# A change to a kernel

A Trainium2 kernel in raw Bass. Each change is traced through the code before it is run; then its result is given, and at the end why.

## The inputs

From the reference program:

~~~python
kernel_name = 'mk_adj_resnorm_d4_adj_256_a24c0c'
~~~

The reference program's inputs, by name, type and shape:

~~~text
x: float32 [4096, 256]
adj: int32 [4096, 4096]
L0_gnn_W: float32 [4, 256, 64]
L0_gnn_a: float32 [4, 128, 1]
L1_gnn_W: float32 [256, 256]
L1_gnn_a1: float32 [64]
L1_gnn_a2: float32 [64]
L2_gnn_W: float32 [256, 256]
L2_gnn_a_src: float32 [256, 1]
L2_gnn_a_dst: float32 [256, 1]
L2_gnn_W_bcdt: float32 [256, 384]
L2_gnn_b_bcdt: float32 [384]
L2_gnn_abp_w: float32 [128, 256]
L2_gnn_abp_b: float32 [256]
L2_gnn_cp_w: float32 [128, 1]
L2_gnn_cp_b: float32 [1]
L2_gnn_W_hz: float32 [256, 1024]
L2_gnn_b_hz: float32 [1024]
L2_gnn_out_w: float32 [512, 256]
L2_gnn_out_b: float32 [256]
L2_gnn_fe1_w: float32 [256, 512]
L2_gnn_fe1_b: float32 [512]
L2_gnn_fe_ln_g: float32 [512]
L2_gnn_fe_ln_b: float32 [512]
L2_gnn_fe2_w: float32 [512, 256]
L2_gnn_fe2_b: float32 [256]
L2_gnn_A: float32 [128]
L2_gnn_D: float32 [1]
L2_gnn_g1_w: float32 [512, 512]
L2_gnn_g1_b: float32 [512]
L2_gnn_g_ln_g: float32 [512]
L2_gnn_g_ln_b: float32 [512]
L2_gnn_g2_w: float32 [512, 256]
L2_gnn_g2_b: float32 [256]
L2_gnn_ln_g: float32 [256]
L2_gnn_ln_b: float32 [256]
L3_gnn_W: float32 [256, 256]
L3_gnn_b: float32 [256]
L3_gnn_a: float32 [256, 1]
~~~

## The kernel

This version passes the check below. Parts that the changes do not touch are left out, as marked.

~~~python
import itertools
from contextlib import ExitStack
import concourse.bass as bass
from concourse import mybir
ds = bass.ds
ALU = mybir.AluOpType
ACT = mybir.ActivationFunctionType
AX = mybir.AxisListType
RMAX = bass.bass_isa.ReduceOp.max
F32 = mybir.dt.float32
BF16 = mybir.dt.bfloat16
FP8 = mybir.dt.float8e4
U8 = mybir.dt.uint8
U32 = mybir.dt.uint32
I32 = mybir.dt.int32
P = 128
N = 4096
F = 256
T = N // P
QT = 4
QUADS = T // QT
H = 4
D = F // H
C = D + 1
PARTS = 3
KW = PARTS * C
KP = 200
GT = 4
GI = GT * P
NG = N // GI
BITS = 8
Q = T // BITS
# ... lines 33 to 35 left out
SLOPES = (0.01, 0.2, 0.2)
EPS = 1e-5
CHUNK = 8
FIRST_CHUNKS = T // CHUNK
UNITS = NG * BITS
UNITS_AHEAD = 2
ROW_AT, KEYS_AT = 3, 2
# ... lines 43 to 50 left out
CREDIT = 2
BY_POOL = range(10, 14)
NORMS = {1: 0, 2: 1, 4: 2}
TURN = {0: 0, 1: 1, 3: 2}
# ... lines 55 to 58 left out
VALUES_MADE = [max(VALUES_ORDER.index(j) for j in range(k + 1)) + 1 for k in range(BITS)]
# ... lines 60 to 81 left out
AHEAD = 3
# ... lines 83 to 91 left out
def kind_step(l):
    return KP if l < 3 else KW
def values_before(l):
    return sum((H - 1) * NG for m in TURN if m < l)
def first_values_before(l):
    return sum(2 * FIRST_CHUNKS for m in TURN if m < l)
B2 = 1.0 - SLOPES[2]
DOWN = 2.0 ** -30
ROW_CAP = 90.0
VW = F + 1
SLOTS = 16
# ... lines 103 to 108 stand in the diff
def relu_slot(m):
    return released(m - DEPTH) + 1 if m >= DEPTH else -1
# ... lines 111 to 114 left out
        self.sem, self.start, self.local, self.base = sem, 0, 0, 0
# ... lines 116 to 127 left out
def gnn_kernel(nc, A, out, last_layer=3):
    with ExitStack() as ctx:
        def sb(name, shape, dt=F32):
            return ctx.enter_context(nc.sbuf_tensor(name, shape, dt))
        def sem(name):
            return ctx.enter_context(nc.semaphore(name))
# ... lines 134 to 137 left out
        values = sb("values", [P, 2, T, 2 * KP], BF16)
# ... lines 139 to 144 left out
        srow = sb("srow", [P, 2, GI])
        arena = sb("arena", [P, T * F])
# ... lines 147 to 149 left out
        scores = sb("scores", [P, 2 * H, T])
        kscores = sb("kscores", [P, H, T])
        kpass = sb("kpass", [P, 2, T])
        emul = sb("emul", [P, 2, H, T])
        cmul = sb("cmul", [P, 2, H, T])
        zrow = sb("zrow", [P, 3, H, T])
        smax = sb("smax", [P, 2, H])
        srcT = sb("srcT", [P, P])
        sums = sb("sums", [P, 2, GT, 2, C])
        quot = sb("quot", [P, 3, GT, C])
        vtmp_pool = sb("vtmp_pool", [P, 2, CHUNK, C])
        ones_row = sums[0:1, 0, :, :, :].rearrange("p t k c -> p (t k c)")[:, 0:P]
        prod = zrow[:, :, :, :].rearrange("p a h t -> p (a h t)")[:, 0:F]
        lnst2 = sb("lnst", [P, 2, QT, 16])
        lnst = lnst2[:, 0]
        exponents = sb("exponents", [P, 1 + GT])
# ... lines 166 to 171 stand in the diff
        packed_bytes = packed[:, :, :].bitcast(U8)
        vroom = values[:, :, :, :].rearrange("p s t c -> p (s t c)").bitcast(F32)
# ... lines 174 to 180 stand in the diff
                self.view, self.at = view, 0
            def take(self, *shape):
# ... lines 183 to 242 left out
        bank = [ctx.enter_context(nc.psum_tensor(f"bank{i}", [P, 512], F32)) for i in range(8)]
# ... lines 244 to 257 left out
        s_packed = sem("packed_stored")
# ... lines 259 to 275 left out
        s_expone = sem("second_exps_made")
        s_h = sem("h_made")
# ... lines 278 to 281 left out
        s_src = sem("src_transposed")
        s_srcst = sem("src_stored")
# ... lines 284 to 289 stand in the diff
        s_emul = sem("layer3_weights_made")
        s_vfirst = sem("dve_values_made")
        s_vbig, s_vcast, s_vrest = sem("values_multiplied"), sem("values_cast"), sem("values_rest")
# ... lines 293 to 308 left out
        E.row_ps, E.shifted = sem("e_row_in_psum"), sem("e_row_shifted")
        E.rowexp, E.row = sem("e_row_exp"), sem("e_row_squared")
        E.cols, E.edge, E.relu, E.w = (sem(n) for n in ("e_columns_ready", "e_edge_made", "e_relu_made", "e_w_made"))
        E.slice, E.bank, E.raw = sem("e_slice_multiplied"), sem("e_bank_done"), sem("e_bank_copied")
# ... lines 313 to 316 left out
        E.whT, E.top, E.exp, E.bdt, E.ba, E.baT, E.hsT = (sem("e_made_" + n) for n in (
# ... lines 318 to 331 left out
        def _(sp):
# ... lines 333 to 346 left out
            def score_rows(l):
# ... lines 348 to 364 left out
                first = 1
                if l == 0:
                    for at in range(1, len(FRONT) - 1):
                        p, g = FRONT[at + 1]
                        sp.wait_ge(s_above, at * BITS)
# ... lines 370 to 375 stand in the diff
            def e_matrices():
                sp.wait_ge(s_packed, T + CREDIT)
                bcdt = A["L2_gnn_W_bcdt"].rearrange("(k p) f -> p k f", p=P)
                sp.dma_start(m_bdtc[:, :, 0:SD], bcdt[:, :, 0:SD]).then_inc(E.weights, 16)
                sp.dma_start(m_bdtc[:, :, SD:2 * SD], bcdt[:, :, 2 * SD:3 * SD]).then_inc(E.weights, 16)
                for name, m in (("fe1_w", m_fe1), ("W_hz", m_hz), ("fe2_w", m_fe2), ("out_w", m_out),
                                ("g1_w", m_g1)):
                    sp.dma_start(m, A[f"L2_gnn_{name}"].rearrange("(k p) f -> p k f", p=P)).then_inc(E.weights, 16)
                sp.dma_start(m_abp, A["L2_gnn_abp_w"]).then_inc(E.weights, 16)
            def e_rows():
                sp.wait_ge(s_unit, (H + H - 1) * UNITS + CREDIT)
# ... lines 387 to 402 left out
            for i in range(X_PIECES):
                if i == 1:
                    sp.wait_ge(s_w, 16 * 2)
# ... lines 406 to 413 stand in the diff
                    sp.wait_ge(s_h, T * 3 + 1)
                    load_weights(3)
                if l == 1:
                    e_rows()
                if l == 2:
                    sp.wait_ge(s_exps, 3)
# ... lines 420 to 426 left out
            with sp.Fori(0, QUADS - 1) as q:
                sp.wait_ge(s_xmade, q * QT + (T * NORMS[4] + QT))
                sp.dma_start(out[ds(q * (QT * P), QT * P), :].rearrange("(t p) f -> p t f", p=P),
                             x[:, ds(q * QT, QT), :]).then_inc(s_out, 16)
# ... lines 431 to 433 left out
            sp.wait_ge(s_out, 16 * (QUADS - 1 + QT))
# ... lines 435 to 437 left out
        def value_parts(eng, chain, vtmp, l, kind, j0, n, p, slot):
            big, rest = vtmp[:, 0, 0:n, :], vtmp[:, 1, 0:n, :]
            factor, hd = (emul[:, kind, p:p + 1], p) if l < 3 else (emul[:, 0, 1:2], 2 * p + kind)
            e = factor[:, :, ds(j0, n)].rearrange("p a n -> p n a")
            k0 = kind * kind_step(l)
            part = [values[:, slot, ds(j0, n), k0 + i * C:k0 + (i + 1) * C] for i in range(PARTS)]
            eng.tensor_copy(big[:, :, D:C], e)
            eng.tensor_tensor(big[:, :, 0:D], h[:, ds(j0, n), hd * D:(hd + 1) * D],
                              e.to_broadcast([P, n, D]), ALU.mult).then_inc(chain.sem, 1)
            eng.wait_ge(chain.sem, chain.next())
            eng.nop(nofuse=True)
            eng.tensor_copy(part[0], big).then_inc(chain.sem, 1)
            eng.wait_ge(chain.sem, chain.next())
            eng.nop(nofuse=True)
            eng.tensor_tensor(rest, big, part[0], ALU.subtract).then_inc(chain.sem, 1)
            eng.wait_ge(chain.sem, chain.next())
            eng.nop(nofuse=True)
            eng.tensor_copy(part[1], rest).then_inc(chain.sem, 1)
            eng.wait_ge(chain.sem, chain.next())
            eng.nop(nofuse=True)
            return eng.tensor_tensor(part[2], rest, part[1], ALU.subtract)
        VALUE_LINKS = 4
        edge_last = arena[:, 0:BITS * Q * WORDS].bitcast(U32).rearrange("p (k q w) -> p k q w", k=BITS, q=Q)
        def first_tiles(l, u):
            out = []
            for kind, vtmp in enumerate((vtmp_dve, vtmp_pool)):
                j = slice(u * CHUNK, (u + 1) * CHUNK)
                factor, hd = (emul[:, kind, 0:1, j], 0) if l < 3 else (emul[:, 0, 1:2, j], kind)
                k0 = kind * kind_step(l)
# ... lines 467 to 472 stand in the diff
            pool.memset(exponents[:, 1:1 + GT], -1.0)
            for i, signal in enumerate((s_quot, s_quot)):
                pool.memset(credits[:, 12 + i:13 + i], 0.0).then_inc(signal, 1)
            pool.memset(ident[:, :], 0.0).then_inc(s_pool, 1)
            pool.wait_ge(s_pool, chain.next())
            pool.affine_select(out=ident[:, :], in_=ident[:, :], compare_op=ALU.not_equal, fill=1.0,
# ... lines 479 to 487 left out
            def load_adj(t):
                if t - STAGED in UNFOLDED:
                    pool.wait_ge(s_packmm, t - STAGED + 1 + CREDIT)
# ... lines 491 to 550 left out
            def values_of(l, p, g, vtmp=vtmp_pool):
                for kind in range(2):
                    made = value_parts(pool, chain, vtmp, l, kind, g * GT, GT, p, p % 2)
# ... lines 554 to 556 left out
            def front():
                values = {0: (0, 3), 1: (1, 2), 2: (4, 5), 3: (6, 7)}
                load_adj(PACKED_FIRST + STAGED - 1)
                for at in range(len(FRONT)):
                    vtmp = vtmp_pool if at else quot
# ... lines 562 to 577 left out
                    if at == 0:
                        pool.wait_ge(s_vfirst, first_values_before(0) + 2 * FIRST_CHUNKS)
                        pool.wait_ge(s_rowexp, 1)
                def third(v):
                    pool.wait_ge(s_unit, (len(FRONT) - 1) * BITS + v + 1 + CREDIT)
# ... lines 583 to 594 left out
                third(7)
                quotient(0, 1, 7, 1)
# ... lines 597 to 610 stand in the diff
                links = 3 if l < 3 else 2
                per_group = VALUE_LINKS * 2 + links
# ... lines 613 to 616 left out
                else:
                    pool.wait_ge(s_vfirst, first_values_before(l) + 2 * FIRST_CHUNKS)
                for p in range(2 if l == 0 else 0, PASSES[l] - (l == 3)):
# ... lines 620 to 626 left out
                    pool.wait_ge(s_unit, p * UNITS + (CREDIT + TURN[l] * H * UNITS))
# ... lines 628 to 673 left out
            def dense2():
# ... lines 675 to 735 left out
                for n in BY_POOL:
                    pool.wait_ge(E.l_h, n + 1)
                    pool.wait_ge(E.l_score, n - 1)
                    pool.tensor_tensor(low3[n % 2], h[:, n * ET:(n + 1) * ET, :],
                                       bvec[:, :].unsqueeze(1).to_broadcast([P, ET, F]), ALU.add).then_inc(E.l_inpool, 1)
# ... lines 741 to 754 left out
        def _(act):
            def copy_xT_half(l, q, half):
                act.wait_ge(s_xtps, q * 2 + (l * 2 * QUADS + half + 2))
                act.activation(xT[q % 2][:, 2 * half:2 * half + 2].rearrange("p t k n -> p (t k n)"), bank[half][:, :],
                               ACT.Copy).then_inc(s_xt, 1)
            def copy_last_scores(l):
# ... lines 761 to 768 stand in the diff
                    last = act.activation(h[:, q * QT + i, :], bank[2 + i][:, 0:F], ACT.Copy)
                    if q < QUADS - 1 or l == 2:
                        last = act.activation(scores[:, :, q * QT + i], bank[2 + i][:, F:F + 2 * H], ACT.Copy)
                    last.then_inc(s_h, 1)
                    if i % 2 == 1 and q + 1 < QUADS:
                        copy_xT_half(l, q + 1, i // 2)
            def elu_low(q):
                act.wait_ge(s_quot, H * NG - NG + CREDIT + q + 1)
                if q >= 3:
                    act.wait_ge(s_eluadd, q - 2)
                act.activation(ex[q % 3], h[:, q * QT:(q + 1) * QT, :], ACT.Relu, scale=-1.0).then_inc(s_elulow, 1)
            def elu_exp(q, low=True):
# ... lines 781 to 783 left out
                act.activation(ex[q % 3], ex[q % 3], ACT.Exp, scale=-1.0).then_inc(s_eluexp, 1)
            def copy_srcT(l):
                act.wait_ge(s_srcps, l + 1)
                act.activation(srcT[:, :], bank[4][:, 0:P], ACT.Copy).then_inc(s_src, 1)
# ... lines 788 to 794 stand in the diff
                    copy_srcT(l)
                    return
                if l == 2:
                    copy_srcT(2)
                act.wait_ge(s_shift, l + 1)
                if l == 2:
                    act.activation(b_col, emul[:, 0, 0, :], ACT.Exp)
                    act.activation(emul[:, 1, 0, :], emul[:, 0, 0, :], ACT.Exp, scale=SLOPES[2]).then_inc(s_exps, 1)
                else:
                    act.activation(emul[:, 0, 0, :], emul[:, 0, 0, :], ACT.Exp).then_inc(s_exps, 1)
            def copy_row(l):
                act.wait_ge(s_rowps, l + 1)
                act.activation(srow[:, 0, :], bank[7][:, :], ACT.Copy).then_inc(s_srow[0], 16)
            def above_ahead(l, n):
# ... lines 809 to 812 left out
                if q == 0:
                    act.wait_ge(s_sides, l * H * UNITS + k - 1 + CREDIT)
                for q in (q, q + 1):
                    last = act.activation(above[:, k % 2, q, :], srow[:, 0, :], ACT.Relu, scale=BIG,
                                          bias=kpass[:, 0, k * Q + q:k * Q + q + 1], saturate=False)
# ... lines 818 to 822 left out
            def store_packed(t, b):
                act.wait_ge(s_packmm, t + 1 + CREDIT)
# ... lines 825 to 836 stand in the diff
                if at is None:
                    sides, rows = gg * (2 * BITS) + (p * UNITS + par * BITS), gg * 16 + p * (NG // 2) * 16
                else:
                    sides, rows = at * BITS, at // 2 * 16
                def above_of(k, qs):
                    if qs[0] == 0:
                        act.wait_ge(s_sides, sides + (l * H * UNITS + k - 1 + CREDIT))
                        if not first:
                            act.nop(nofuse=True)
                    for q in qs:
                        last = act.activation(above[:, k % 2, q, :], srow[:, par, :], ACT.Relu, scale=BIG,
                                              bias=kpass[:, p % 2, k * Q + q:k * Q + q + 1], saturate=False)
# ... lines 849 to 852 left out
                if not first:
                    row_there()
                    act.nop(nofuse=True)
                    for k in range(BITS):
# ... lines 857 to 860 left out
                            elu_low(elu)
                        if elu is not None and k == 6:
# ... lines 863 to 868 stand in the diff
                        if at is not None:
                            stores_behind(at, k)
                    next(one)
                    if k >= UNITS_AHEAD:
                        above_of(k + 1, (0,))
                    next(one)
# ... lines 875 to 917 left out
            def relu(m):
# ... lines 919 to 925 left out
                act.activation(w2[:, m % DEPTH, :], srow[:, g % 2, :], ACT.Relu, scale=b_col[:, jt:jt + 1],
                               bias=c_neg[:, jt:jt + 1]).then_inc(E.relu, 1)
# ... lines 928 to 939 left out
            def dense2():
                act.wait_ge(E.ready, 1)
                def gates(i, b):
# ... lines 943 to 948 left out
                    act.activation(z_tanh[:, b % 2, :], ps[:, EI:2 * EI], ACT.Tanh, scale=0.5,
                                   bias=c_hz_half[:, b:b + 1]).then_inc(E.z, 1)
                def linear(half, ps, gain, shift, lin, tanh, made):
                    for b in (2 * half, 2 * half + 1):
                        src = ps[:, (b % 2) * EI:(b % 2 + 1) * EI]
                        act.activation(lin[:, b, :], src, ACT.Identity, scale=gain[:, b:b + 1],
                                       bias=shift[:, b:b + 1])
                        last = act.activation(tanh[:, b, :], src, ACT.Tanh, scale=gain[:, b:b + 1],
                                              bias=shift[:, b:b + 1])
# ... lines 958 to 1000 left out
                for i in range(EG):
                    old, j, g = 2 <= i, i - 2, i // 2
                    for slot in range(SLOTS):
# ... lines 1004 to 1013 left out
                        if slot == 4:
                            for t in range(ET):
                                act.wait_ge(E.top, i * ET + t + 1)
                                act.activation(dt_exp[:, t, :], bdt[:, t, SD:2 * SD], ACT.Exp,
                                               bias=top_dt[:, t:t + 1], accum_out=sum_dt[:, t:t + 1])\
# ... lines 1019 to 1118 left out
        def _(pe):
            def x_across(l, q, half):
                if l == 0 and half == 0 and q % (QUADS // X_PIECES) == 0:
                    pe.wait_ge(s_x[q // (QUADS // X_PIECES)], 16)
                for i in (2 * half, 2 * half + 1):
                    if l > 0:
                        pe.wait_ge(s_xmade, q * QT + (NORMS[l] * T + i + 1))
                    for k in range(2):
# ... lines 1127 to 1132 stand in the diff
                for i in tiles:
                    pe.wait_ge(s_xt, q * 2 + (l * 2 * QUADS + i // 2 + 1))
                    for k in range(2):
                        last = pe.matmul(bank[6][:, i * 2 * H:(i + 1) * 2 * H], xT[q % 2][:, i, k, :],
                                         weights[:, k, F:F + 2 * H], start=(i == 0 and k == 0),
                                         stop=(i == QT - 1 and k == 1), skip_group_check=True)
                if tiles[-1] == QT - 1:
                    last.then_inc(s_scoreps, 1)
            def dense(l, q):
                if q == 0:
                    for half in range(2):
                        x_across(l, 0, half)
                    pe.wait_ge(s_wfix, l + 1)
                    pe.wait_ge(s_h, l * T + 1)
                width = F + 2 * H
                last_quad = q == QUADS - 1 and l < 2
                if last_quad:
                    scores_first(l, q, (0, 1))
                    width = F
                for i in range(QT):
                    if last_quad and i == 1:
                        scores_first(l, q, (2, 3))
                    if q > 0:
                        pe.wait_ge(s_h, (q - 1) * QT + (l * T + i + 2))
                    if l > 0 and q == 0 and 2 + i == GT:
                        pe.wait_ge(s_sums, l * SUMS + 1)
                    pe.wait_ge(s_xt, q * 2 + (l * 2 * QUADS + i // 2 + 1))
                    for k in range(2):
# ... lines 1161 to 1166 stand in the diff
                raw = t in UNFOLDED
                tile = adj_in[:, t % STAGED, :] if raw else adj_bf[:, t % 2, :]
                slices = BITS if raw else BITS // 2
                pe.wait_ge(s_adjbf, t + 1)
                for k in range(slices):
                    for q in range(Q):
                        j = k * Q + q
                        last = pe.matmul(bank[b][:, q * P:(q + 1) * P], tile[:, j * P:(j + 1) * P],
                                         powers[:, k, :], start=(k == 0 and q == 0),
                                         stop=(k == slices - 1 and q == Q - 1), skip_group_check=True)
                last.then_inc(s_packmm, 1)
            def pack_first(t):
                pe.wait_ge(s_packed, t + 1)
                pack(t, 6 + t % 2)
            def first_row(l):
                pe.wait_ge(s_h, T * l + GT + 1)
                if l == 0:
                    pe.wait_ge(s_packed, ROW_AT - 1 + CREDIT)
# ... lines 1185 to 1188 left out
            def src_rows(l):
                pe.wait_ge(s_h, T * (l + 1) + 1)
# ... lines 1191 to 1261 left out
            def attention(l):
                if l == 0:
                    for at, (p, g) in enumerate(FRONT):
# ... lines 1265 to 1267 left out
                        group(0, p, at % 2, at, packs_of(at), first=(at == 0),
                              made=VALUES_MADE if (p, g) == (1, 0) else None)
                for p in range(l == 0, PASSES[l]):
                    one_pass(l, p)
            def dense2():
# ... lines 1273 to 1280 left out
                def across(ps, tiles, made):
# ... lines 1282 to 1474 left out
            pe.matmul(bank[7][:, 0:2 * F], ones_row, avec[0:1, :, :].rearrange("p s f -> p (s f)"),
                      start=True, stop=True).then_inc(s_aps, 1)
            for i, signal in enumerate((s_unit, s_unit, s_packmm, s_packmm, s_xtps)):
                pe.transpose(bank[i][:, 0:P], ident[:, :], ident[:, :]).then_inc(signal, 1)
            for l in range(last_layer + 1):
                if l == 3:
                    dense2()
                if l < 3:
                    for q in range(QUADS):
                        dense(l, q)
                        if l == 0 and 1 <= q <= PACKED_WOVEN:
                            if q == 1:
                                pe.wait_ge(s_powers, 1)
                            if q == ROW_AT + 1:
                                pe.wait_ge(s_srow[0], 16)
                            pack_first(q - 1)
                        if l < 2 and q == ROW_AT:
# ... lines 1492 to 1501 left out
        def _(dve):
# ... lines 1503 to 1556 left out
            def add_to_x(l, q):
                xq, hq = (m[:, q * QT:(q + 1) * QT, :] for m in (x, h))
                if l == 1:
                    dve.wait_ge(s_elumax, q + 1)
                    dve.tensor_tensor(xq, xq, ex[q % 3], ALU.add).then_inc(s_eluadd, 1)
                else:
                    dve.wait_ge(s_quot, l * H * NG - NG + CREDIT + q + 1)
# ... lines 1564 to 1583 left out
            def between(l):
                for q in range(AHEAD, QUADS):
# ... lines 1586 to 1588 left out
                    if q == AHEAD:
                        evacuate(l - 1, 1, 1, H * NG)
                    else:
# ... lines 1592 to 1599 stand in the diff
                    .then_inc(s_kfirst, 1)
            def masks(l, unit, k, words):
                r = k % 2
                shift = (6 - k, ALU.logical_shift_left) if k <= 6 else (1, ALU.logical_shift_right)
# ... lines 1604 to 1607 left out
                dve.wait_ge(s_unit, unit - 1 + CREDIT)
                dve.tensor_tensor(pos[:, r], edge[:, r], above[:, r].bitcast(U32), ALU.bitwise_and).then_inc(s_dve, 1)
# ... lines 1610 to 1612 left out
            def masks_ahead(l):
                chain.enter(0, LINKS[l])
                if l == 0:
                    dve.wait_ge(s_packed, GT + CREDIT)
                for _ in masks(l, TURN[l] * H * UNITS, 0, packed[:, :, 0:WORDS]):
# ... lines 1618 to 1629 stand in the diff
                        .then_inc(s_vbig, 1)
            def first_rests(l, u):
# ... lines 1632 to 1642 stand in the diff
                      3: ((first_rests, 2), (first_products, 3), (first_lasts, 2)),
                      5: ((first_rests, 3), (first_lasts, 3))}
            def constants2():
                dve.wait_ge(E.rows, E_ROWS)
                dve.tensor_tensor(row["b_bdt"][:, SD:], row["b_bdt"][:, SD:], row_A, ALU.add)
                dve.tensor_tensor(w_c, w_c, row_cp.unsqueeze(1).to_broadcast([P, 2, SD]), ALU.mult)
# ... lines 1649 to 1657 left out
                dve.tensor_reduce(ecol[:, 30:31], row_bc, AX.X, ALU.add).then_inc(s_dve, 1)
                dve.wait_ge(s_dve, chain.next())
                dve.tensor_tensor(c_one, c_one, ecol[:, 30:31], ALU.add).then_inc(E.ready, 1)
            def stats2():
                constants2()
                dve.memset(hv[:, :, F:VW], 1.0)
                dve.wait_ge(s_h, T * 3 + 1)
                dve.tensor_reduce(smax[:, 0, 0:1], scores[:, H:H + 1, :], AX.X, ALU.max).then_inc(s_pmax, 1)
                dve.wait_ge(s_max, 3)
                dve.nop(nofuse=True)
                dve.tensor_scalar(emul[:, 0, 0, :], scores[:, H, :], smax[:, 1, 0:1], None, ALU.subtract)\
                    .then_inc(s_shift, 1)
                shift_row(0)
                dve.wait_ge(s_exps, 3)
# ... lines 1672 to 1684 left out
            def square_row(g):
                dve.wait_ge(E.rowexp, g + 1)
                dve.nop(nofuse=True)
                dve.scalar_tensor_tensor(out=srow[:, g % 2, :], in0=srow[:, g % 2, :], scalar=DOWN,
                                         in1=srow[:, g % 2, :], op0=ALU.mult, op1=ALU.mult).then_inc(E.row, 1)
# ... lines 1690 to 1708 left out
            def stats(l):
                n = H if l < 3 else 1
                if l < 3:
                    dve.wait_ge(s_h, T * l + (T - QT + 1))
                    dve.wait_ge(s_lastscores, l + 1)
                src, dst = scores[:, 0:H, :], scores[:, H:H + n, :] if l < 3 else scores3
                dve.tensor_reduce(smax[:, 0, 0:n], dst, AX.X, ALU.max).then_inc(s_pmax, 1)
                if l < 2:
                    dve.tensor_scalar(kpass[:, 0, UNITS_AHEAD * Q:], scores[:, H, UNITS_AHEAD * Q:], BIG, None, ALU.mult)\
# ... lines 1718 to 1730 stand in the diff
                    dve.tensor_scalar(zrow[:, 0, 0, :], sums3, 0.0, None, ALU.not_equal).then_inc(s_dve, 1)
                    dve.wait_ge(s_dve, chain.next())
                    dve.wait_ge(s_exps, 4)
                    dve.tensor_tensor(emul[:, 0, 1, :], emul[:, 0, 0, :], zrow[:, 0, 0, :], ALU.mult)\
# ... lines 1735 to 1743 left out
            def banks_ready(l, count):
                dve.wait_ge(s_unit, count * BITS + (TURN[l] * H * UNITS + CREDIT))
                dve.wait_ge(s_quot, count + (TURN[l] * H * NG + CREDIT - 2))
# ... lines 1747 to 1752 left out
            def output_norm(q, k):
                xq, hq = (m[:, ds(q * QT, QT), :] for m in (x, h))
                if k == 2:
                    dve.wait_ge(s_quot, q + (2 * H * NG + (PASSES[3] - 1) * NG + 1 + CREDIT))
# ... lines 1757 to 1775 left out
            def group(l, g, gg, par, banks_before, norm=None, first=False, front=None, fold=None, ahead=None,
# ... lines 1777 to 1781 left out
                for k in range(BITS):
                    unit = g * BITS + (TURN[l] * H * UNITS + k)
                    r = k % 2
                    shift = (6 - k, ALU.logical_shift_left) if k <= 6 else (1, ALU.logical_shift_right)
# ... lines 1786 to 1788 left out
                        words = packed[:, :, front * WORDS:(front + 1) * WORDS]
                    if front is not None and g > 0 and k == 0:
# ... lines 1791 to 1797 stand in the diff
                    if l == 3:
                        dve.wait_ge(s_unit, unit - 1 + CREDIT)
# ... lines 1800 to 1804 left out
                        if first:
                            for step, u in FIRST3.get(k, ()):
                                step(l, u)
                    elif not first:
                        for _ in masks(l, unit, k, words):
# ... lines 1810 to 1817 stand in the diff
                        made = masks(l, unit, k, words)
                        next(made)
                        if k % 2 == 0:
                            first_rests(l, k // 2)
                        next(made)
                        if k % 2 == 0:
                            first_lasts(l, k // 2)
                        for _ in made:
# ... lines 1826 to 1889 left out
            def last_rows():
# ... lines 1891 to 1899 left out
                for it in range(GT):
# ... lines 1901 to 1906 left out
                    for k in range(2):
                        columns = tile[:, F - width + k * D:F - width + (k + 1) * D]
                        made = dve.scalar_tensor_tensor(out=columns, in0=total[:, k, 0:D], scalar=inverse[:, k],
# ... lines 1910 to 1918 left out
            def dense2():
# ... lines 1920 to 1962 left out
                def hs2_of(i):
# ... lines 1964 to 1966 left out
                    made = hs2[:, i % 2]
# ... lines 1968 to 2143 left out
            for l in range(last_layer + 1):
                if l == 3:
                    dense2()
                if l == 0:
                    fold_first_weights()
                    for t in range(PACKED_FIRST):
                        for half in range(2):
                            if t < PACKED_FIRST - 1:
                                convert(t, half)
                        if 1 <= t <= PACKED_WOVEN:
# ... lines 2154 to 2163 stand in the diff
                    stats(l)
                    attention(l)
# ... lines 2166 to 2169 left out
def kernel(**inputs):
# ... lines 2171 to 2176 left out
    for name, a in inputs.items():
        a = _np.ascontiguousarray(a)
        arrays[f"in_{name}_dram"] = a
        args[name] = nc.dram_tensor(f"in_{name}_dram", a.shape, _mybir.dt.from_np(a.dtype),
                                    kind="ExternalInput").ap()
# ... lines 2182 to 2185 left out
~~~

## The check

Each version is built for the chip and then run in the instruction-level simulator with its race detector on. The run must end, and the outputs must be finite and agree with the reference within bounds. A version can fail by a data race, a semaphore race, a deadlock, NaN or inf, wrong values, a read of memory that it has not written, or a refusal by the build. The simulator fills memory that was never written with NaN and refuses most reads of bytes that still belong to an earlier tile. The race detector takes semaphore waits and drains, with what follows from them, as order. Queue order serves between TensorE's matmuls and transposes, except in the row-tile case below; on another engine it does not order a compute instruction's write after an earlier compute instruction's read, whatever the distance. It also counts as data races, when nothing orders them, two engines on one PSUM bank and 32-partition quadrant, reads included; two matmuls from different row tiles of one tiling mode into one bank and quadrant; and two Pool instructions in which different Q7 cores both read or both write the same 16 partitions, the cores being counted from each operand's start partition. A wait on an engine's compute instruction covers its earlier compute instructions. Most reads of SBUF or PSUM bytes last written under another tensor's name are refused, padding included.

## Change 1, to the kernel above

~~~diff
--- before.py
+++ after.py
@@ -103,6 +103,11 @@
 SLICES = EG * SLOTS
 DEPTH = 6
 LEAD = 4
+PRE = {0: 1, 1: 1, 3: 0}
+LN2 = 0.6931471805599453
+ROUND = 1.5 * 2.0 ** 23
+def late_values_before(l):
+    return sum(2 * (FIRST_CHUNKS - PRE[m]) for m in TURN if m < l)
 def released(m):
     unit = m // Q
     return unit * Q + Q - 1 if unit % BITS == BITS - 1 else m
@@ -166,6 +171,10 @@
         minus_half, minus_one = exponents[:, 0:1], exponents[:, 1:1 + GT].unsqueeze(2)
         credits = sb("credits", [P, 16])
         ident = sb("ident", [P, P])
+        tops = sb("tops", [P, 16])
+        top_part, grid_part, grid_all, top_ref, bias_part, bias_all, top_one = (
+            tops[:, 0:1], tops[:, 1:3], tops[:, 3:5], tops[:, 5:7], tops[:, 7:8], tops[:, 8:9], tops[0:1, 9:10])
+        ratio = tops[:, 10:12]
         powers = sb("powers", [P, BITS, P], BF16)
         adj_in = arena[:, 0:6144].bitcast(BF16).rearrange("p (s n) -> p s n", s=STAGED)
         adj_bf = arena[:, 6144:8192].bitcast(BF16).rearrange("p (t n) -> p t n", t=2)
@@ -174,7 +183,7 @@
         tiles_room = vroom[:, T * KP:]
         xT_rooms = (tiles_room[:, 0:QT * F], tiles_room[:, QT * F + CHUNK * 2 * C:2 * QT * F + CHUNK * 2 * C])
         vtmp_dve = tiles_room[:, QT * F:QT * F + CHUNK * 2 * C].rearrange("p (a n c) -> p a n c", a=2, c=C)
-        ex = [vroom[:, i * QT * F:(i + 1) * QT * F].rearrange("p (t f) -> p t f", t=QT) for i in range(3)]
+        ex = [arena[:, i * QT * F:(i + 1) * QT * F].rearrange("p (t f) -> p t f", t=QT) for i in range(3)]
         xT = [xt.rearrange("p (t k n) -> p t k n", t=QT, k=2) for xt in xT_rooms]
         class Room:
             def __init__(self, view):
@@ -284,6 +293,9 @@
         s_pmax = sem("partition_max")
         s_max = sem("max_made")
         s_shift = sem("shifts_made")
+        s_part, s_partT, s_partone, s_spread = (sem("part_max_" + n) for n in ("made", "across", "one", "spread"))
+        s_grid, s_partshift, s_partexp, s_early = (sem("early_" + n) for n in ("grid", "shifted", "exp", "values"))
+        s_ratio = sem("ratio_of_maxima")
         s_rowshift = sem("row_shifts_made")
         s_rowexp = sem("row_factors_made")
         s_exps = sem("exps_made")
@@ -370,6 +382,8 @@
                         load((at + 1) % 2, p * NG + g)
                     first = len(FRONT) // 2
                 load_weights(l + 1)
+                if l == 1:
+                    e_matrices()
                 with sp.Fori(first, H * NG // 2) as gg:
                     for slot in range(2):
                         load_next(gg, slot)
@@ -406,8 +420,6 @@
                 piece = slice(i * (T // X_PIECES), (i + 1) * (T // X_PIECES))
                 sp.dma_start(x[:, piece, :], A["x"].rearrange("(t p) f -> p t f", p=P)[:, piece, :]).then_inc(s_x[i], 16)
             for l in range(4):
-                if l == 1:
-                    e_matrices()
                 if l < 2:
                     score_rows(l)
                 if l == 2:
@@ -467,6 +479,8 @@
                 part = [values[:, 0, j, k0 + i * C:k0 + (i + 1) * C] for i in range(PARTS)]
                 out.append((vtmp, factor.rearrange("p a n -> p n a"), h[:, j, hd * D:(hd + 1) * D], part))
             return out if l == 3 else out[::-1]
+        part_row, part_spread = bank[5][0:1, 3 * P:4 * P], bank[5][:, 3 * P - 1:3 * P]
+        ones_part = srow[0:1, 1, GI - P:GI]
         @block.gpsimd
         def _(pool):
             chain = Chain(s_pool)
@@ -597,14 +611,17 @@
                 chain.settle()
             def row_factors(l):
                 pool.wait_ge(s_vfirst, first_values_before(l) + 2)
+                pool.wait_ge(s_shift, l + 1)
                 src, top = scores[:, 0:H, :], smax[:, 1, 0:H].unsqueeze(2).to_broadcast([P, H, T])
                 z, az, m = (zrow[:, i] for i in range(3))
                 pool.tensor_tensor(z, src, top, ALU.add).then_inc(s_rowshift, 1)
-                pool.wait_ge(s_rowshift, 4 * l + 1)
+                pool.wait_ge(s_rowshift, 5 * l + 1)
                 pool.tensor_scalar(az, z, SLOPES[l], None, ALU.mult).then_inc(s_rowshift, 1)
-                pool.wait_ge(s_rowshift, 4 * l + 2)
+                pool.wait_ge(s_rowshift, 5 * l + 2)
                 pool.tensor_tensor(m, z, az, ALU.subtract).then_inc(s_rowshift, 1)
-                pool.wait_ge(s_rowshift, 4 * l + 3)
+                pool.wait_ge(s_rowshift, 5 * l + 3)
+                pool.tensor_scalar(m[:, 0], m[:, 0], bias_all, None, ALU.add).then_inc(s_rowshift, 1)
+                pool.wait_ge(s_rowshift, 5 * l + 4)
                 pool.tensor_scalar(cmul[:, 0], m, 0.0, None, ALU.min)
                 pool.tensor_scalar(cmul[:, 1], m, -1.0, 0.0, ALU.mult, ALU.min).then_inc(s_rowshift, 1)
             def attention(l):
@@ -761,8 +778,14 @@
                 act.wait_ge(s_scoreps, l + 1)
                 act.activation(scores[:, :, T - QT:T], bank[6][:, 0:QT * 2 * H].rearrange("p (t c) -> p c t", c=2 * H),
                                ACT.Copy).then_inc(s_lastscores, 1)
+            def part_exps(l):
+                act.wait_ge(s_partshift, l + 1)
+                act.activation(emul[:, 1, 0, 0:CHUNK], emul[:, 0, 0, 0:CHUNK], ACT.Exp, scale=SLOPES[l], bias=bias_part)
+                act.activation(emul[:, 0, 0, 0:CHUNK], emul[:, 0, 0, 0:CHUNK], ACT.Exp).then_inc(s_partexp, 1)
             def copy_quad_h(l, q):
                 for i in range(QT):
+                    if (l, q, i) in ((0, 5, 2), (1, 6, 3)):
+                        part_exps(l)
                     if l < 2 and q == QUADS - 1 and i == 1:
                         exps(l)
                     act.wait_ge(s_hps, q * QT + (l * T + i + 1))
@@ -788,7 +811,8 @@
             def exps(l):
                 act.wait_ge(s_shift, l + 1)
                 e = emul[:, :, :, :].rearrange("p k h t -> p k (h t)")
-                act.activation(e[:, 1], e[:, 0], ACT.Exp, scale=SLOPES[l]).then_inc(s_expone, 1)
+                act.activation(e[:, 1, 0:T], e[:, 0, 0:T], ACT.Exp, scale=SLOPES[l], bias=bias_all)
+                act.activation(e[:, 1, T:], e[:, 0, T:], ACT.Exp, scale=SLOPES[l]).then_inc(s_expone, 1)
                 act.activation(e[:, 0], e[:, 0], ACT.Exp).then_inc(s_exps, 1)
             def stats(l):
                 if l < 2:
@@ -825,12 +849,12 @@
                 act.activation(packed_bytes[:, :, t * P:(t + 1) * P],
                                bank[b][:, :].rearrange("p (q n) -> p q n", q=Q), ACT.Copy).then_inc(s_packed, 1)
             def row_factors(l):
-                act.wait_ge(s_rowshift, 4 * (l + 1))
+                act.wait_ge(s_rowshift, 5 * (l + 1))
                 c = cmul[:, :, :, :].rearrange("p k h t -> p k (h t)")
                 act.activation(c, c, ACT.Exp).then_inc(s_rowexp, 1)
             def first_cast(l, u, i):
                 for kind, (vtmp, _, _, part) in enumerate(first_tiles(l, u)):
-                    act.wait_ge((s_vbig, s_vrest)[i], first_values_before(l) + 2 * u + kind + 1)
+                    act.wait_ge((s_vbig, s_vrest)[i], late_values_before(l) + 2 * (u - PRE[l]) + kind + 1)
                     act.activation(part[i], vtmp[:, i], ACT.Copy).then_inc(s_vcast, 1)
                     yield
             def group(l, p, gg, par, first=False, at=None, elu=None):
@@ -863,6 +887,8 @@
                             elu_exp(elu, low=False)
                     return
                 for k in range(0, BITS, 2):
+                    if k // 2 < PRE[l]:
+                        continue
                     one, two = (first_cast(l, k // 2, i) for i in range(2))
                     if k >= UNITS_AHEAD:
                         above_of(k, range(Q))
@@ -1127,6 +1153,14 @@
                         last = pe.transpose(bank[half][:, (i % 2 * 2 + k) * P:(i % 2 * 2 + k + 1) * P],
                                             x[:, q * QT + i, k * P:(k + 1) * P], ident[:, :])
                 last.then_inc(s_xtps, 1)
+            def part_across(l):
+                pe.wait_ge(s_part, l + 1)
+                pe.matmul(part_row, top_part, ident[:, :], start=True, stop=True, skip_group_check=True)\
+                    .then_inc(s_partT, 1)
+            def part_spread_of(l):
+                pe.wait_ge(s_partone, l + 1)
+                pe.matmul(part_spread, ones_part, top_one, start=True, stop=True, skip_group_check=True)\
+                    .then_inc(s_spread, 1)
             def scores_first(l, q, tiles):
                 if l == 0:
                     pe.wait_ge(s_packed, (PACKED_WOVEN - 1) // 2 * 2 + 1 + CREDIT)
@@ -1161,6 +1195,10 @@
                         last = pe.matmul(bank[2 + i][:, 0:width], xT[q % 2][:, i, k, :], weights[:, k, 0:width],
                                          start=(k == 0), stop=(k == 1))
                     last.then_inc(s_hps, 1)
+                    if (l, q, i) in ((0, 4, 1), (1, 6, 0)):
+                        part_across(l)
+                    if (l, q, i) in ((0, 4, 3), (1, 6, 1)):
+                        part_spread_of(l)
                     if i % 2 == 1 and q + 1 < QUADS:
                         x_across(l, q + 1, i // 2)
             def pack(t, b):
@@ -1592,8 +1630,70 @@
                         normalize(l, q - 1)
                     if l == 1 and q == AHEAD + 2:
                         first_keys(1)
+                    if l == 1 and q == AHEAD + 3:
+                        part_max(1)
                 normalize(l, QUADS - 1)
                 chain.settle()
+            def part_max(l):
+                dve.wait_ge(s_h, T * l + CHUNK + 1)
+                dve.memset(ones_part, 1.0)
+                dve.tensor_reduce(top_part, scores[:, H, 0:CHUNK], AX.X, ALU.max).then_inc(s_part, 1)
+            def part_one(l):
+                dve.wait_ge(s_partT, l + 1)
+                dve.tensor_reduce(top_one, part_row, AX.X, ALU.max).then_inc(s_partone, 1)
+            def grid_of(l, top, grid, made):
+                dve.tensor_scalar(grid[:, 0:1], top, 1.0 / LN2, ROUND, ALU.mult, ALU.add)
+                dve.tensor_scalar(grid[:, 1:2], top, SLOPES[l] / LN2, ROUND, ALU.mult, ALU.add).then_inc(made, 1)
+            def references(l, grid, bias, at):
+                dve.tensor_scalar(top_ref, grid, ROUND, LN2, ALU.subtract, ALU.mult).then_inc(s_grid, 1)
+                dve.wait_ge(s_grid, 5 * l + at)
+                dve.scalar_tensor_tensor(out=bias, in0=top_ref[:, 0:1], scalar=SLOPES[l], in1=top_ref[:, 1:2],
+                                         op0=ALU.mult, op1=ALU.subtract)
+            def part_shift(l):
+                dve.wait_ge(s_spread, l + 1)
+                grid_of(l, part_spread, grid_part, s_grid)
+                dve.wait_ge(s_grid, 5 * l + 1)
+                references(l, grid_part, bias_part, 2)
+                dve.tensor_scalar(emul[:, 0, 0, 0:CHUNK], scores[:, H, 0:CHUNK], top_ref[:, 0:1], None, ALU.subtract)\
+                    .then_inc(s_partshift, 1)
+            def early_values_of(l):
+                made = TURN[l] * 10
+                dve.wait_ge(s_partexp, l + 1)
+                tiles = first_tiles(l, 0)
+                for vtmp, factor, columns, _ in tiles:
+                    dve.tensor_copy(vtmp[:, 0, :, D:C], factor)
+                    dve.tensor_tensor(vtmp[:, 0, :, 0:D], columns, factor.to_broadcast([P, CHUNK, D]), ALU.mult)\
+                        .then_inc(s_early, 1)
+                for i, (vtmp, _, _, part) in enumerate(tiles):
+                    dve.wait_ge(s_early, made + 1 + i)
+                    dve.tensor_copy(part[0], vtmp[:, 0]).then_inc(s_early, 1)
+                for i, (vtmp, _, _, part) in enumerate(tiles):
+                    dve.wait_ge(s_early, made + 3 + i)
+                    dve.tensor_tensor(vtmp[:, 1], vtmp[:, 0], part[0], ALU.subtract).then_inc(s_early, 1)
+                for i, (vtmp, _, _, part) in enumerate(tiles):
+                    dve.wait_ge(s_early, made + 5 + i)
+                    dve.tensor_copy(part[1], vtmp[:, 1]).then_inc(s_early, 1)
+                for i, (vtmp, _, _, part) in enumerate(tiles):
+                    dve.wait_ge(s_early, made + 7 + i)
+                    dve.tensor_tensor(part[2], vtmp[:, 1], part[1], ALU.subtract).then_inc(s_early, 1)
+            def rescale(l):
+                grid_of(l, smax[:, 1, 0:1], grid_all, s_grid)
+                dve.wait_ge(s_grid, 5 * l + 3)
+                dve.tensor_tensor(ratio, grid_part, grid_all, ALU.subtract).then_inc(s_ratio, 1)
+                references(l, grid_all, bias_all, 4)
+                dve.tensor_copy(smax[:, 1, 0:1], top_ref[:, 0:1]).then_inc(s_grid, 1)
+                dve.wait_ge(s_ratio, 3 * l + 1)
+                dve.tensor_scalar(ratio, ratio, -127.0, ROUND + 127.0, ALU.max, ALU.add).then_inc(s_ratio, 1)
+                dve.wait_ge(s_ratio, 3 * l + 2)
+                dve.tensor_scalar(ratio.bitcast(U32), ratio.bitcast(U32), 23, None, ALU.logical_shift_left)\
+                    .then_inc(s_ratio, 1)
+                dve.wait_ge(s_grid, 5 * l + 5)
+            def rescaled_values(l):
+                dve.wait_ge(s_ratio, 3 * l + 3)
+                dve.wait_ge(s_early, (TURN[l] + 1) * 10)
+                for kind in range(2):
+                    chunk = values[:, 0, 0:CHUNK, kind * KP:kind * KP + KW]
+                    dve.tensor_scalar(chunk, chunk, ratio[:, kind:kind + 1], None, ALU.mult).then_inc(s_vfirst, 1)
             def first_keys(l):
                 dve.wait_ge(s_h, T * l + UNITS_AHEAD * Q + 1)
                 dve.tensor_scalar(kpass[:, 0, 0:UNITS_AHEAD * Q], scores[:, H, 0:UNITS_AHEAD * Q], BIG, None, ALU.mult)\
@@ -1618,12 +1718,12 @@
                     pass
             def first_products(l, u):
                 if l == 3 and u > 0:
-                    dve.wait_ge(s_vrest, first_values_before(l) + 2 * u)
+                    dve.wait_ge(s_vrest, late_values_before(l) + 2 * u)
                 if l < 2 and u == FIRST_CHUNKS - 1:
                     dve.wait_ge(s_h, T * (l + 1) + 1)
                 for i, (vtmp, factor, columns, _) in enumerate(first_tiles(l, u)):
-                    if l < 2 and u == 0 and i == 1:
-                        dve.wait_ge(s_exps, l + 1)
+                    if l < 2 and u == PRE[l]:
+                        dve.wait_ge((s_expone, s_exps)[i], l + 1)
                     big = vtmp[:, 0]
                     dve.tensor_copy(big[:, :, D:C], factor)
                     dve.tensor_tensor(big[:, :, 0:D], columns, factor.to_broadcast([P, CHUNK, D]), ALU.mult)\
@@ -1632,11 +1732,11 @@
                 if l == 3 and u > 0:
                     dve.wait_ge(s_vfirst, first_values_before(l) + 2 * u)
                 for kind, (vtmp, _, _, part) in enumerate(first_tiles(l, u)):
-                    dve.wait_ge(s_vcast, 2 * (first_values_before(l) + 2 * u) + kind + 1)
+                    dve.wait_ge(s_vcast, 2 * (late_values_before(l) + 2 * (u - PRE[l])) + kind + 1)
                     dve.tensor_tensor(vtmp[:, 1], vtmp[:, 0], part[0], ALU.subtract).then_inc(s_vrest, 1)
             def first_lasts(l, u):
                 for kind, (vtmp, _, _, part) in enumerate(first_tiles(l, u)):
-                    dve.wait_ge(s_vcast, 2 * (first_values_before(l) + 2 * u) + kind + 3)
+                    dve.wait_ge(s_vcast, 2 * (late_values_before(l) + 2 * (u - PRE[l])) + kind + 3)
                     dve.tensor_tensor(part[2], vtmp[:, 1], part[1], ALU.subtract).then_inc(s_vfirst, 1)
             FIRST3 = {0: ((first_rests, 0),),
                       1: ((first_lasts, 0), (first_products, 1), (first_rests, 1), (first_products, 2), (first_lasts, 1)),
@@ -1718,13 +1818,15 @@
                         .then_inc(s_kpass, 1)
                     dve.tensor_scalar(kscores[:, :, :], dst, BIG, None, ALU.mult)
                 dve.wait_ge(s_max, l + 1)
+                if l < 2:
+                    rescale(l)
                 top = smax[:, 1, 0:n].unsqueeze(2).to_broadcast([P, n, T])
                 shifted = dve.tensor_tensor(emul[:, 0, 0:n, :], dst, top, ALU.subtract)
                 if l < 2:
                     shifted.then_inc(s_shift, 1)
+                    rescaled_values(l)
                     if l == 0:
                         convert(PACKED_FIRST - 1, 0)
-                    dve.wait_ge(s_expone, l + 1)
                     return
                 if l == 3:
                     shifted.then_inc(s_shift, 1)
@@ -1791,7 +1893,7 @@
                         dve.wait_ge(s_packed, (FRONT[g][1] + 1) * GT + CREDIT)
                     if first and k == 0:
                         dve.memset(credits[:, 2:3], 0.0).then_inc(s_sums, 1)
-                    if first and k % 2 == 0 and (l < 3 or k == 0):
+                    if first and k % 2 == 0 and (l < 3 or k == 0) and k // 2 >= PRE[l]:
                         first_products(l, k // 2)
                     if l == 0 and first and k == 0:
                         convert(PACKED_FIRST - 1, 1)
@@ -1810,8 +1912,6 @@
                             pass
                     elif k < UNITS_AHEAD:
                         if k == 0:
-                            first_rests(l, 0)
-                            first_lasts(l, 0)
                             for _ in masks(l, unit + 1, 1, words):
                                 pass
                     else:
@@ -2154,10 +2254,22 @@
                             store_packed(t - 1, 6 + (t - 1) % 2)
                         if t == KEYS_AT:
                             first_keys(0)
+                            part_max(0)
+                        if t == KEYS_AT + 1:
+                            part_one(0)
+                        if t == KEYS_AT + 2:
+                            part_shift(0)
+                        if t == KEYS_AT + 3:
+                            early_values_of(0)
                 elif l < 3:
                     between(l)
+                if l == 1:
+                    part_one(1)
+                    part_shift(1)
                 if l < 2:
                     masks_ahead(l)
+                if l == 1:
+                    early_values_of(1)
                 if l == 2:
                     stats2()
                 else:
~~~

### Trace

1. Hunks in order.
 - Constants `PRE`, `LN2`, `ROUND` and `late_values_before`.
 - `tops` [P,16] in SBUF, with views.
 - `ex` moves from `vroom` (values slot 0) to `arena[:, 0:3072]`.
 - New semaphores `s_part` through `s_ratio`.
 - `e_matrices` moves into `score_rows(1)`, after `load_weights(2)`.
 - `part_row = bank[5][0:1, 384:512]`, `part_spread = bank[5][:, 383:384]`, and `ones_part` in `srow`.
 - Pool `row_factors`: a wait on `s_shift`, a bias add, and 4 steps become 5.
 - ACT: `part_exps` at (0,5,2) and (1,6,3), split `exps`, renumbered waits, a skipped first chunk.
 - PE: `part_across` and `part_spread_of` inside `dense`.
 - DVE: the partial maximum, early values and rescale functions, `first_products` renumbered, and calls in the layer loops.

2. `late_values_before`. With FIRST_CHUNKS = 32/8 = 4, layer 0 late counts are 2*(4-1) = 6. Layer 1 starts at 6, layer 3 at 12. `first_cast` waits for `s_vbig` at 2*(u-1)+kind+1: 1 and 2 for u=1, 5 and 6 for u=3. `first_products` skips u=0, so the increments match. `s_vfirst` still gets 2 for the first chunk, now from `rescaled_values`, so `first_values_before` stays right at 8 per layer. These counts agree.

3. `s_grid` per layer: `grid_of` 1, `references` 2, the second `grid_of` 3, `references` 4, copy into `smax` 5. The waits are 5l+1, 5l+2, 5l+3, 5l+4 and 5l+5, all on DVE increments. `s_ratio` has 3 per layer, waited at 3l+1 to 3l+3. `s_early` has 10 per layer: 2 products, 2 casts, 2 rests, 2 casts, 2 last parts. The waits made+1+i to made+7+i name the matching producers. `s_rowshift` has 5 per layer on Pool, and ACT waits 5*(l+1). These close.

4. `ex` in the arena, 3*4*256 = 3072 words. Does it overwrite adjacency data still in use? `elu_low` waits for `s_quot` late in layer 0, far behind all packing, and `store_packed` on ACT has waited for `s_packmm`. Could the E matrices collide with `ex`? Their loads now follow the start of `score_rows(1)`. Its lines 348 to 364 are left out, so the exact wait is not visible; the move is later than before.

5. Deadlock for layer 0. DVE runs `part_max(0)` at t=2 after needing `s_h` 9, and `part_one(0)` at t=3 after the store of tile 2, whose pack PE issues after dense q=3. PE needs `s_part` at (0,4,1) and `s_partone` at (0,4,3), both reachable. `part_shift(0)` at t=4 needs the pack after dense q=4, and ACT needs `s_partshift` only at (0,5,2). No cycle shows here.

6. Operands. `part_across` multiplies `top_part` [128,1] with `ident` [128,128] into a [1,128] output. `part_spread_of` multiplies [1,128] with [1,1] into [128,1]. Both outputs lie in one bank in fp32 and start at partition 0. `ones_part` is memset before `s_part`, and `top_one` is written before `s_partone`. These are legal and written before use.

7. Bank 5 neighbours. `dense` writes `bank[2 + i][:, 0:width]`, so i=3 uses bank 5, columns 0:264. ACT reads it in `copy_quad_h`: `act.activation(h[:, q * QT + i, :], bank[2 + i][:, 0:F], ACT.Copy)`, then the score columns. The new columns 383:512 are disjoint in bytes but share the bank. The Trainium skill's PSUM page states that two engines on one bank and quadrant collide even at disjoint columns, and that guarding must go by bank and quadrant.

8. Is `part_across(0)` at (0,4,1) ordered after ACT's read of tile 15 (q=3, i=3, bank 5)? `s_h` carries one credit: tile (q-1,i) is index (q-1)*4+i and the wait is (q-1)*4+i+2. At (4,1) the wait is 12+1+2 = 15, which covers tiles 0 to 13. The `s_xt` wait is 4*2+0+1 = 9, raised by `copy_xT_half(0, 4, 0)` after tile 13 is copied. `s_part` comes from DVE, where `part_max` has waited only for `s_h` 9. None of these waits covers the read of tile 15.

9. Is DVE's read of `part_row` in `part_one(0)` ordered before PE's next write to bank 5? PE goes on to i=2 with `s_h` 16 and to i=3 with `s_h` 17, then writes tile 19 into bank 5, 0:264. Only after that, at (0,4,3), does `part_spread_of` wait for `s_partone`. So DVE may read bank 5, quadrant 0, while PE writes tile 19 there. No printed wait stands between.

10. Is `part_spread_of(0)` ordered against ACT's copy of tile 19? The code issues `last.then_inc(s_hps, 1)` for tile 19, and then the spread matmul writes column 383 on all 128 partitions. ACT waits for `s_hps` = 4*4+3+1 = 20 and then reads bank 5. PE's only new wait is `s_partone`, from DVE, which knows nothing of tile 19's copy. The increment came from the matmul before the spread, so ACT is not ordered after the spread either. The pair is open on all four quadrants. PE's next bank 5 wait, `s_h` 21 at q=5, i=3, comes too late.

11. `part_shift(0)` on DVE reads `part_spread` after `s_spread` 1. ACT's copy of tile 19 reads the same bank and quadrants, and PE's tile 23 write at q=5 waits for `s_h` and `s_xt`, neither of which covers DVE's read. Layer 1 repeats the form: at (1,6,0) the wait is `s_h` 32+20+0+2 = 54, covering tiles through (5,0), while (5,3) in bank 5 may still be read.

12. Weighing. Counters, write-before-read and the layer 0 wait cycle close. Bank 5 is shared between the dense stream and the new partial maximum, with no wait between PE and ACT or between PE and DVE. Step 10 needs no hidden line: write and read are on different engines and ordered by nothing printed. An order-based detector meets it in layer 0, before any value matters. The forecast is a data race of the PSUM bank kind.

Verdict before the run: it fails with a data race (chance of passing: 7 in 100).

### Result

The version failed with a data race.

~~~text
PsumBankConflict: PSUM bank conflict (core 0): PE WRITE(bank5) and the earlier Activation READ(bank5) both use PSUM bank 5, partitions 0-31, and nothing orders them: the earlier instruction is Activation instruction #44 and engine PE is only synchronized with Activation instructions through #40.
Prior Instruction I-4681 : ACT Activation out=[dt.float32@scores_set+15:[[256, 128], [32, 8]]] in=[dt.float32@bank5_set+256:[[512, 128], [1, 8]], 0, 1, 0] func=ActivationFunctionType.Copy  update:S[h_made]++1
Current Instruction I-8988 :  PE Matmult wait:S[part_max_made]>=1 out=[dt.float32@bank5_set+384:[[512, 1], [1, 128]]] in=[dt.float32@ident_set:[[128, 128], [1, 128]], dt.float32@tops_set:[[16, 128], [1, 1]]] start_tensor_calc=True stop_tensor_calc=True tile_size=(128, 32) tile_position=(0, 0)  update:S[part_max_across]++1
~~~

## Trying a fix

Steps 8 to 11 found this. Activation #44 is the score copy of tile 15; PE's s_h 15 reaches only #40. Bank 5 needs four handovers: tile copy, part_row, part_spread, next tile, in both layers, with part_shift(0) moved earlier so that PE can await it.

~~~diff
--- before.py
+++ after.py
@@ -1154,5 +1154,6 @@
                                             x[:, q * QT + i, k * P:(k + 1) * P], ident[:, :])
                 last.then_inc(s_xtps, 1)
-            def part_across(l):
+            def part_across(l, q):
+                pe.wait_ge(s_h, q * QT + (l * T + 1))
                 pe.wait_ge(s_part, l + 1)
                 pe.matmul(part_row, top_part, ident[:, :], start=True, stop=True, skip_group_check=True)\
@@ -1197,7 +1198,9 @@
                     last.then_inc(s_hps, 1)
                     if (l, q, i) in ((0, 4, 1), (1, 6, 0)):
-                        part_across(l)
-                    if (l, q, i) in ((0, 4, 3), (1, 6, 1)):
+                        part_across(l, q)
+                    if (l, q, i) in ((0, 4, 2), (1, 6, 1)):
                         part_spread_of(l)
+                    if (l, q, i) in ((0, 4, 2), (1, 6, 2)):
+                        pe.wait_ge(s_grid, 5 * l + 1)
                     if i % 2 == 1 and q + 1 < QUADS:
                         x_across(l, q + 1, i // 2)
@@ -2258,5 +2261,4 @@
                         if t == KEYS_AT + 1:
                             part_one(0)
-                        if t == KEYS_AT + 2:
                             part_shift(0)
                         if t == KEYS_AT + 3:
~~~

PE now waits for s_h 17 and 57, covering tiles (3,3) and (5,3), spreads before the fourth tile, and writes that tile only after s_grid 1 or 6 shows part_spread read. In layer 0 the DVE reaches part_shift after storing tile 2, packed before dense q=4, so no cycle appears. The main risk is a second fault that this one hid, perhaps in the arena or the moved matrix loads, whose surroundings are left out. Chance of passing: 72 in 100.

The patched version failed with a data race.

~~~text
RaceCondition: Single-core race (core 0)
WRITE(emul) without proper synchronization with prior op READ(emul) which is Activation instruction #89, but this WRITE is only synchronized with Activation instructions through #85.
Prior Instruction I-4754 : ACT Activation wait:S[shifts_made]>=1 out=[dt.float32@emul_set+128:[[256, 128], [1, 32]]] in=[dt.float32@emul_set:[[256, 128], [1, 32]], dt.float32@tops_set+8:[[16, 128], [1, 1]], 0.01, 0] func=ActivationFunctionType.Exp 
Current Instruction I-4756 : ACT Activation out=[dt.float32@emul_set:[[256, 128], [1, 128]]] in=[dt.float32@emul_set:[[256, 128], [1, 128]], 0, 1, 0] func=ActivationFunctionType.Exp  update:S[exps_made]++1
~~~

### A second try, on top of the first

The bank 5 race is gone; another that it hid now shows. In exps(0), Activation #89, I-4754, reads emul 0:32 with bias_all; I-4756, two places later in queue, overwrites emul 0:128, yet ACT is ordered only through its own #85. Queue order does not place a write after an earlier read on ACT. The change split the scaled exponential in two and left the in-place one without a wait. The second half already raises s_expone, once per layer, and a wait on it covers the first half, so s_expone l + 1 supplies the order with no new signal. part_exps has the same form over 0:CHUNK: its first instruction needs a signal of its own. s_partexp can carry both, with waits at 2l + 1 on ACT and 2l + 2 on the DVE.

~~~diff
--- before.py
+++ after.py
@@ -781,5 +781,7 @@
             def part_exps(l):
                 act.wait_ge(s_partshift, l + 1)
-                act.activation(emul[:, 1, 0, 0:CHUNK], emul[:, 0, 0, 0:CHUNK], ACT.Exp, scale=SLOPES[l], bias=bias_part)
+                act.activation(emul[:, 1, 0, 0:CHUNK], emul[:, 0, 0, 0:CHUNK], ACT.Exp, scale=SLOPES[l], bias=bias_part)\
+                    .then_inc(s_partexp, 1)
+                act.wait_ge(s_partexp, 2 * l + 1)
                 act.activation(emul[:, 0, 0, 0:CHUNK], emul[:, 0, 0, 0:CHUNK], ACT.Exp).then_inc(s_partexp, 1)
             def copy_quad_h(l, q):
@@ -814,4 +816,5 @@
                 act.activation(e[:, 1, 0:T], e[:, 0, 0:T], ACT.Exp, scale=SLOPES[l], bias=bias_all)
                 act.activation(e[:, 1, T:], e[:, 0, T:], ACT.Exp, scale=SLOPES[l]).then_inc(s_expone, 1)
+                act.wait_ge(s_expone, l + 1)
                 act.activation(e[:, 0], e[:, 0], ACT.Exp).then_inc(s_exps, 1)
             def stats(l):
@@ -1662,5 +1665,5 @@
             def early_values_of(l):
                 made = TURN[l] * 10
-                dve.wait_ge(s_partexp, l + 1)
+                dve.wait_ge(s_partexp, 2 * (l + 1))
                 tiles = first_tiles(l, 0)
                 for vtmp, factor, columns, _ in tiles:
~~~

Both in-place exponentials now follow the completed reads. s_expone reaches 1 and 2, one per layer; s_partexp reaches 2 and 4, matching the DVE's new count. Each ACT wait names an instruction already issued by ACT, so neither can deadlock. The numbering of s_partexp is the only new count. What remains is the chance of a further hidden fault in layer 1, in the arena or in values, since the run stopped in layer 0. Chance of passing: 66 in 100.

The patched version passed the check.

The check confirms the bank 5 handovers and the `exps` order together; the patched version was not run on a chip. The patch cures both faults. It gives up overlap: PE holds its fourth tile until DVE has read `part_spread`. "PE's s_h 15 reaches only #40" is off by one: `s_h` 15 ends at tile 13's score copy, #39, and `s_xt` 9 covers #40. The `part_exps` wait was not tested alone. The second run had passed `part_exps(0)`, which precedes `exps(0)` in ACT's queue, without that wait and reported nothing there, so no run shows that its first instruction "needs a signal of its own"; by the rule, the wait gives the missing order.

## Why change 1 failed

Two rules decide the case. The message and the Trainium skill's PSUM page give the first: two engines on one bank and 32-partition quadrant need an order even at disjoint columns. Before the change, `dense` and `copy_quad_h` handed bank 5 back and forth through `s_hps` and `s_h`.

The check gives the second: on ACT, queue order does not place a write after an earlier read. Here the old `exps` had no wait either. It read all of `e[:, 0]` in one instruction and then rewrote the same range in place. The version passed, likely because the rewriting instruction's own read has the same extent as the earlier one; the split ended that match.

On a chip, if the bank accesses overlap, that page gives `PSUM_COLLISION` and wrong data for the reader; not run.

The trace in hindsight. Step 8 decided the first fault: its `s_h` 15, `s_xt` 9 and tile 15 recount correctly and give the reported pair. Step 12 rested its ranking on step 10's pair, the spread against the copy of tile 19; the message shows that step 8's pair was met first.

The further bank 5 pairs of steps 9, 10 and 11 recount (17, 20, 21 and 54), but the first run stopped before them, so they are likely and were not reported. The patched version orders them too.

The second fault was within reach of the printed code. Step 1 lists the split `exps`, but no step sets its first read against the in-place write two instructions later.

Step 4 left the moved weight loads open on omitted lines. The patched version keeps that move and passes the check, which reported nothing there.

To carry over. When a new matmul borrows spare columns of a PSUM bank, list every other engine's access to that bank and quadrant, and check that the waits reached at the insertion point cover the latest of them, not merely the data the matmul needs. Check too that the next access to that bank and quadrant by another engine is ordered after the new matmul, and that the next matmul into them is ordered after the new reads. When an instruction in front of an in-place write is split, check again that the write is ordered after each part's read.
